# Cross-attention with residual, then top-4 routed experts and a shared expert

A Trainium2 kernel in raw Bass, and a series of changes to it. Each change is traced through the code, then its result is given.

The kernel runs eight pairs of batches through LayerNorm, query projection, attention over 1500 context rows, a second LayerNorm, gating and a shared expert, in loops that each engine runs on its own queue and that overlap neighbouring pairs. VectorE computes a place for every token's four choices, and Pool scatters (token, weight) entries into `entries`, which holds one region of 1024 rows per expert followed by dump rows for the padding partitions. VectorE then builds `plan`, the tile counts and the order of the active experts, and a second set of loops runs one tile of 128 entries at a time. In it SP loads entries into the eight slots of `ring` and weights into two buffers, Pool gathers rows of `h_rows`, TensorE, ScalarE and VectorE compute the expert, and Pool adds `y_sb` into `out`. Named semaphores order the handovers between engines and DMAs, in the loops with counts taken from the pair, turn or tile index.

## The inputs

The reference program's inputs, by name, type and shape:

~~~text
x: float32 [16, 56, 512]
ctx_4096: float32 [16, 1500, 512]
L0_xattn_Wq: float32 [512, 512]
L0_xattn_bq: float32 [512]
L0_xattn_Wk: float32 [512, 512]
L0_xattn_bk: float32 [512]
L0_ffn_gate_w: float32 [16, 512]
L0_ffn_bias: float32 [16]
L0_ffn_Wg: float32 [16, 256, 512]
L0_ffn_Wu: float32 [16, 256, 512]
L0_ffn_Wd: float32 [16, 512, 256]
L0_ffn_Sg: float32 [256, 512]
L0_ffn_Su: float32 [256, 512]
L0_ffn_Sd: float32 [512, 256]
~~~

## The kernel

This version passes the check below.

~~~python
import concourse.bass as bass
from concourse import mybir
from contextlib import ExitStack
import numpy as np
BATCH, TEXT, DIM = 16, 56, 512
CTX = 1500
EXPERTS, INNER, TOPK = 16, 256, 4
P = 128
KD = DIM // P
KI = INNER // P
PAIRS = BATCH // 2
HALF = P // 2
PAIR_TOKENS = 2 * TEXT
TOKENS = BATCH * TEXT
ROW_TILE = 125
ROW_TILES = CTX // ROW_TILE
GROUPS = 3
PER_GROUP = ROW_TILES // GROUPS
CHUNKS = 3
CHUNK = CTX // CHUNKS
SPRAY = 112
SCALE = float(DIM) ** -0.5
EPS = 1e-5
REGION = 1024
TILES_MAX = -(-TOKENS // P)
DUMP = EXPERTS * REGION
RING = 8
WFREE = KD * 2 * INNER + KI * DIM
C_ID, C_TRI, C_IOTA, C_REGION = 0, P, 2 * P, 2 * P + EXPERTS
C_VALID = C_REGION + EXPERTS
C_DUMP = C_VALID + 1
C_STEP = C_DUMP + TOPK
C_TOK = C_STEP + 1
C_THR = C_TOK + 1
C_ALL = C_THR + TILES_MAX
class Chain:
    def __init__(self, eng, sem):
        self.eng, self.sem, self.base, self.n = eng, sem, 0, 0
    def mark(self, ins):
        ins.then_inc(self.sem, 1)
        self.n += 1
    def link(self, ins):
        self.mark(ins)
        self.eng.wait_ge(self.sem, self.base + self.n)
    def body(self, start, i, per):
        self.base, self.n = start + i * per, 0
    def now(self):
        return self.base + self.n
def moe_attention_kernel(nc, x, ctx, ctx_t, wq_t, bq, wk, bk, gate_t, gate_b, experts, shared,
                         consts, entry_init, out):
    fp32, bf16 = mybir.dt.float32, mybir.dt.bfloat16
    i32, u32 = mybir.dt.int32, mybir.dt.uint32
    ALU, ACT, AX = mybir.AluOpType, mybir.ActivationFunctionType, mybir.AxisListType
    h_rows = nc.dram_tensor("h_rows", [TOKENS + P, DIM], fp32, kind="Internal").ap()
    entries = nc.dram_tensor("entries", [DUMP + PAIRS * TOPK * P, 2], i32, kind="Internal").ap()
    x_v = x.rearrange("(r b) t d -> b t r d", b=2)
    nat_v = ctx.rearrange("(r b) (p g c) d -> r g p b (c d)", b=2, g=GROUPS, c=PER_GROUP)
    es = ExitStack()
    with es:
        def sb(name, shape, dt=fp32):
            return es.enter_context(nc.sbuf_tensor(name, shape, dt))
        def sem(name):
            return es.enter_context(nc.semaphore(name))
        ctx_cols = sb("ctx_cols", [P, KD * 2 * CTX])
        ctx_rows = sb("ctx_rows", [P, GROUPS, 2, PER_GROUP * DIM])
        xs = sb("xs", [P, PAIRS, DIM])
        wq_sb = sb("wq_sb", [P, KD, DIM])
        wk_sb = sb("wk_sb", [P, KD, DIM])
        shared_sb = sb("shared_sb", [P, WFREE])
        gate_sb = sb("gate_sb", [P, KD, EXPERTS])
        gate_bias = sb("gate_bias", [P, EXPERTS])
        bq_sb = sb("bq_sb", [P, KD])
        bk_sb = sb("bk_sb", [P, KD])
        cst = sb("cst", [P, C_ALL])
        tri = sb("tri", [P, P], bf16)
        ones = sb("ones", [P, P], bf16)
        zero_rows = sb("zero_rows", [P, DIM])
        neg_half = sb("neg_half", [P, 1])
        xn = sb("xn", [P, DIM])
        xn_t = sb("xn_t", [P, KD, P])
        q_t = sb("q_t", [P, KD, P])
        g_t = sb("g_t", [P, KD, P])
        probs = sb("probs", [P, CTX])
        probs_t = sb("probs_t", [P, ROW_TILES * P])
        h = sb("h", [P, DIM])
        h_t = sb("h_t", [P, KD, P])
        acc = sb("acc", [P, DIM])
        expo = sb("expo", [P, KI, P])
        expo1 = sb("expo1", [P, KI, P])
        recip = sb("recip", [P, KI, P])
        gated = sb("gated", [P, KI, P])
        z = sb("z", [P, KI, P])
        stats = sb("stats", [P, 6])
        mean_var = sb("mean_var", [P, 2])
        var_eps = sb("var_eps", [P, 1])
        rstd = sb("rstd", [P, 1])
        row_max = sb("row_max", [P, 1])
        max_c = sb("max_c", [P, 1])
        exp_bias = sb("exp_bias", [P, 1])
        row_sum = sb("row_sum", [P, 1])
        row_inv = sb("row_inv", [P, 1])
        c_sb = sb("c_sb", [P, 1])
        g_exp = sb("g_exp", [P, EXPERTS])
        g_exp1 = sb("g_exp1", [P, EXPERTS])
        g_sig = sb("g_sig", [P, EXPERTS])
        g_score = sb("g_score", [P, EXPERTS])
        top = sb("top", [P, 8])
        top_i = sb("top_i", [P, 8], u32)
        top_f = sb("top_f", [P, TOPK])
        w_sum = sb("w_sum", [P, 1])
        w_inv = sb("w_inv", [P, 1])
        onehot = sb("onehot", [P, TOPK, EXPERTS])
        picked = sb("picked", [P, EXPERTS])
        mask = sb("mask", [P, EXPERTS], bf16)
        base = sb("base", [P, EXPERTS])
        rank = sb("rank", [P, EXPERTS])
        rank_sel = sb("rank_sel", [P, TOPK, EXPERTS])
        place_f = sb("place_f", [P, TOPK])
        place = sb("place", [P, TOPK], i32)
        dump_at = sb("dump_at", [P, TOPK])
        token = sb("token", [P, 1])
        entry = sb("entry", [P, TOPK, 2], i32)
        cnt = sb("cnt", [1, EXPERTS])
        above = sb("above", [1, EXPERTS, TILES_MAX])
        n_tiles = sb("n_tiles", [1, EXPERTS])
        active = sb("active", [1, EXPERTS])
        incl = sb("incl", [1, EXPERTS])
        excl = sb("excl", [1, EXPERTS])
        turn = sb("turn", [1, EXPERTS, EXPERTS])
        turn_on = sb("turn_on", [1, EXPERTS, EXPERTS])
        turn_n = sb("turn_n", [1, EXPERTS, EXPERTS])
        turn_e = sb("turn_e", [1, EXPERTS, EXPERTS])
        plan_f = sb("plan_f", [1, 2 * EXPERTS + 2])
        plan = sb("plan", [1, 2 * EXPERTS + 2], i32)
        ring = sb("ring", [P, RING, 2], i32)
        take_at = sb("take_at", [P, 1], i32)
        add_at = sb("add_at", [P, 1], i32)
        taken = sb("taken", [P, DIM])
        taken_t = sb("taken_t", [P, KD, P])
        y_sb = sb("y_sb", [P, DIM])
        ident = cst[:, C_ID:C_ID + P]
        iota16 = cst[:, C_IOTA:C_IOTA + EXPERTS]
        region = cst[:, C_REGION:C_REGION + EXPERTS]
        valid = cst[:, C_VALID:C_VALID + 1]
        scores = es.enter_context(nc.psum_tensor("scores", [P, CHUNKS, 512], fp32))
        b3, b4, b5, b6, b7 = (es.enter_context(nc.psum_tensor(n, [P, 512], fp32))
                              for n in ("b3", "b4", "b5", "b6", "b7"))
        x_loaded, c_loaded = sem("x_loaded"), sem("c_loaded")
        wq_loaded, wk_loaded, sh_loaded = sem("wq_loaded"), sem("wk_loaded"), sem("sh_loaded")
        cols_loaded = [sem(f"cols_loaded{k}") for k in range(KD)]
        rows_loaded = [sem(f"rows_loaded{g}") for g in range(GROUPS)]
        cols_used, rows_used = sem("cols_used"), sem("rows_used")
        init_ready, init_stored = sem("init_ready"), sem("init_stored")
        var_ready, rstd_ready, xn_ready = sem("var_ready"), sem("rstd_ready"), sem("xn_ready")
        xt_ready, xnt_ready = sem("xt_ready"), sem("xnt_ready")
        q_ready, qt_ready, g_ready, gt_ready, c_read = (sem("q_ready"), sem("qt_ready"), sem("g_ready"),
                                                       sem("gt_ready"), sem("c_read"))
        scores_ready, bias_ready, probs_ready = sem("scores_ready"), sem("bias_ready"), sem("probs_ready")
        pt_ready, ptt_ready, attended_ready = sem("pt_ready"), sem("ptt_ready"), sem("attended_ready")
        x1_ready, h_ready, ht_ready, htt_ready = sem("x1_ready"), sem("h_ready"), sem("ht_ready"), sem("htt_ready")
        gate_ready, gexp_ready, mask_ready = sem("gate_ready"), sem("gexp_ready"), sem("mask_ready")
        rank_ready, rank_read, entries_ready = sem("rank_ready"), sem("rank_read"), sem("entries_ready")
        entries_stored, h_stored, acc_stored = sem("entries_stored"), sem("h_stored"), sem("acc_stored")
        up_ready, expo_ready, z_ready, y_ready, acc_ready = (sem("up_ready"), sem("expo_ready"), sem("z_ready"),
                                                             sem("y_ready"), sem("acc_ready"))
        plan_ready, entry_loaded, entry_free = sem("plan_ready"), sem("entry_loaded"), sem("entry_free")
        expert_loaded = [sem(f"expert_loaded{i}") for i in range(2)]
        expert_used = [sem(f"expert_used{i}") for i in range(2)]
        gathered, taken_used, tt_ready = sem("gathered"), sem("taken_used"), sem("tt_ready")
        ysb_ready, added = sem("ysb_ready"), sem("added")
        waited = sem("waited")
        dve_step, pool_step = sem("dve_step"), sem("pool_step")
        block = es.enter_context(nc.Block())
        def settle(eng):
            eng.sem_inc(waited, 1)
        expert_w = [ctx_cols[:, i * WFREE:(i + 1) * WFREE] for i in range(2)]
        @block.sync
        def _(sp):
            sp.dma_start(cst[:], consts).then_inc(c_loaded, 16)
            for b in range(2):
                sp.dma_start(xs[HALF * b:HALF * b + TEXT, :, :], x_v[b]).then_inc(x_loaded, 16)
            for b in range(2):
                sp.dma_start(xs[HALF * b + TEXT:HALF * (b + 1), :, :], entry_init[1]).then_inc(x_loaded, 16)
            sp.dma_start(wq_sb[:], wq_t).then_inc(wq_loaded, 16)
            sp.dma_start(bq_sb[:], bq).then_inc(wq_loaded, 16)
            sp.dma_start(wk_sb[:], wk).then_inc(wk_loaded, 16)
            sp.dma_start(bk_sb[:], bk).then_inc(wk_loaded, 16)
            def load_cols(r, k):
                sp.dma_start(ctx_cols[:, k * 2 * CTX:(k + 1) * 2 * CTX],
                             ctx_t[bass.ds(r, 1), k, :, :].rearrange("a p n -> (a p) n")).then_inc(cols_loaded[k], 16)
            def load_rows(r, g):
                v = nat_v[bass.ds(r, 1), g, :, :, :].rearrange("a p b n -> (a p) b n")
                sp.dma_start(ctx_rows[0:SPRAY, g, :, :], v[0:SPRAY]).then_inc(rows_loaded[g], 16)
                sp.dma_start(ctx_rows[SPRAY:ROW_TILE, g, :, :], v[SPRAY:ROW_TILE]).then_inc(rows_loaded[g], 16)
            for k in range(KD):
                load_cols(0, k)
            for g in range(GROUPS):
                load_rows(0, g)
            sp.dma_start(gate_sb[:], gate_t).then_inc(sh_loaded, 16)
            sp.dma_start(gate_bias[:], gate_b.to_broadcast([P, EXPERTS])).then_inc(sh_loaded, 16)
            sp.dma_start(shared_sb[:], shared).then_inc(sh_loaded, 16)
            sp.dma_start(entries[0:DUMP, :].rearrange("(p n) c -> p (n c)", p=P), entry_init[0]).then_inc(init_stored, 16)
            sp.wait_ge(init_ready, 1)
            sp.dma_start(h_rows[TOKENS:TOKENS + P, :], zero_rows[:]).then_inc(init_stored, 16)
            sp.dma_start(out[TOKENS:TOKENS + P, :], zero_rows[:]).then_inc(init_stored, 16)
            with sp.Fori(0, PAIRS - 1) as r:
                for k in range(KD):
                    sp.wait_ge(cols_used, r * KD + (k + 1))
                    load_cols(r + 1, k)
                for g in range(GROUPS):
                    sp.wait_ge(rows_used, r * GROUPS + (g + 1))
                    load_rows(r + 1, g)
            sp.wait_ge(cols_used, KD * PAIRS)
            sp.wait_ge(plan_ready, 1)
            sp.wait_ge(entries_stored, PAIRS * TOPK * 16)
            t = sp.alloc_register("sp_tile")
            sp.reg_mov(t, 0)
            with sp.Fori(0, EXPERTS // 2) as turn2:
                for s in range(2):
                    n = sp.value_load(plan[0:1, bass.ds(turn2 * 2 + s, 1)], min_val=0, max_val=TILES_MAX)
                    e = sp.value_load(plan[0:1, bass.ds(turn2 * 2 + (EXPERTS + s), 1)], min_val=0, max_val=EXPERTS - 1)
                    with sp.If(n > 0):
                        sp.wait_ge(expert_used[s], turn2)
                        sp.dma_start(expert_w[s], experts[bass.ds(e, 1), :, :].rearrange("a p n -> (a p) n")
                                     ).then_inc(expert_loaded[s], 16)
                        settle(sp)
                        with sp.Fori(0, n) as j:
                            tv = sp.snap(t, min_val=0, max_val=EXPERTS * TILES_MAX)
                            free, loaded = sp.snap(tv + 1), sp.snap(tv * 16)
                            slot, at = sp.snap(tv % RING), sp.snap((e * (REGION // P) + j) * P)
                            sp.wait_ge(entry_free, free)
                            settle(sp)
                            sp.wait_ge(entry_loaded, loaded)
                            settle(sp)
                            sp.dma_start(ring[:, bass.ds(slot, 1), :].rearrange("p a c -> p (a c)"),
                                         entries[bass.ds(at, P), :]
                                         ).then_inc(entry_loaded, 16)
                            sp.reg_add(t, t, 1)
        @block.gpsimd
        def _(pool):
            nc.gpsimd.memset(neg_half[:], -0.5).then_inc(pool_step, 1)
            nc.gpsimd.memset(zero_rows[:], 0.0).then_inc(init_ready, 1)
            pool.sem_inc(entry_free, RING)
            pool.wait_ge(pool_step, 1)
            def power(i):
                pool.wait_ge(var_ready, i + 1)
                nc.gpsimd.tensor_tensor(rstd[:], var_eps[:], neg_half[:], ALU.pow).then_inc(rstd_ready, 1)
            def scatter(r):
                pool.wait_ge(entries_ready, r + 1)
                settle(pool)
                for k in range(TOPK):
                    nc.gpsimd.indirect_dma_start(
                        entries[:, :], bass.IndirectOffsetOnAxis(ap=place[:, k:k + 1], axis=0),
                        entry[:, k, :], None).then_inc(entries_stored, 16)
            power(0)
            power(1)
            pool.wait_ge(init_stored, 48)
            with pool.Fori(1, PAIRS - 1) as p:
                power(p * 2)
                power(p * 2 + 1)
                scatter(p - 1)
            power(2 * PAIRS - 2)
            scatter(PAIRS - 2)
            power(2 * PAIRS - 1)
            scatter(PAIRS - 1)
            pool.wait_ge(plan_ready, 1)
            lead = pool.value_load(plan[0:1, 2 * EXPERTS + 1:2 * EXPERTS + 2], min_val=TOKENS * TOPK // P - 2,
                                   max_val=TOKENS * TOPK // P + EXPERTS)
            pool.wait_ge(h_stored, PAIRS * 32)
            pool.wait_ge(acc_stored, PAIRS * 32)
            def gather(t):
                pool.wait_ge(entry_loaded, (t + 1) * 16)
                nc.gpsimd.tensor_copy(take_at[:], ring[:, bass.ds(t % RING, 1), 0]).then_inc(pool_step, 1)
            def gather_start(t):
                pool.wait_ge(taken_used, t)
                settle(pool)
                nc.gpsimd.indirect_dma_start(taken[:], None, h_rows[:, :],
                                             bass.IndirectOffsetOnAxis(ap=take_at[:, 0:1], axis=0)
                                             ).then_inc(gathered, 16)
            def add(t):
                pool.wait_ge(added, t * 16)
                settle(pool)
                nc.gpsimd.indirect_dma_start(out[:, :], bass.IndirectOffsetOnAxis(ap=add_at[:, 0:1], axis=0),
                                             y_sb[:], None, compute_op=ALU.add).then_inc(added, 16)
            def add_index(t):
                nc.gpsimd.tensor_copy(add_at[:], ring[:, bass.ds(t % RING, 1), 0]).then_inc(entry_free, 1)
            def take(t):
                pool.wait_ge(gathered, t * 16)
                gather(t)
                pool.wait_ge(pool_step, t + 2)
                gather_start(t)
            def give(t):
                pool.wait_ge(added, t * 16)
                pool.wait_ge(ysb_ready, t + 1)
                add_index(t)
                pool.wait_ge(entry_free, t + (RING + 1))
                add(t)
            take(0)
            take(1)
            with pool.Fori(0, lead) as t:
                take(t + 2)
                give(t)
            pool.wait_ge(gathered, (lead + 2) * 16)
            gather_start(lead + 2)
            give(lead)
            give(lead + 1)
            pool.wait_ge(added, (lead + 2) * 16)
            pool.wait_ge(gathered, (lead + 3) * 16)
        @block.tensor
        def _(pe):
            def transposes(bank, src):
                for k in range(KD):
                    last = nc.tensor.transpose(bank[:, k * P:(k + 1) * P], src[:, k * P:(k + 1) * P], ident)
                return last
            def x_transpose(p, bank):
                pe.wait_ge(xn_ready, p + 1)
                transposes(bank, xn).then_inc(xt_ready, 1)
            def project(p):
                pe.wait_ge(xnt_ready, p + 1)
                for m in range(KD):
                    for k in range(KD):
                        last = nc.tensor.matmul(b6[:, m * P:(m + 1) * P], wq_sb[:, k, m * P:(m + 1) * P],
                                                xn_t[:, k, :], start=(k == 0), stop=(k == KD - 1))
                last.then_inc(q_ready, 1)
                pe.wait_ge(qt_ready, p + 1)
                for m in range(KD):
                    for k in range(KD):
                        last = nc.tensor.matmul(b7[:, m * P:(m + 1) * P], wk_sb[:, k, m * P:(m + 1) * P],
                                                q_t[:, k, :], start=(k == 0), stop=(k == KD - 1))
                last.then_inc(g_ready, 1)
            def project_bias(p):
                for k in range(KD):
                    last = nc.tensor.matmul(b3[:, 32:33], q_t[:, k, :], bk_sb[:, k:k + 1],
                                            start=(k == 0), stop=(k == KD - 1))
                last.then_inc(g_ready, 1)
            def score(p):
                pe.wait_ge(gt_ready, p + 1)
                pe.wait_ge(probs_ready, p)
                for k in range(KD):
                    pe.wait_ge(cols_loaded[k], (p + 1) * 16)
                    for n in range(CHUNKS):
                        for b in range(2):
                            at = (2 * k + b) * CTX + n * CHUNK
                            last = nc.tensor.matmul(scores[HALF * b:HALF * (b + 1), n, 0:CHUNK],
                                                    g_t[:, k, HALF * b:HALF * (b + 1)],
                                                    ctx_cols[:, at:at + CHUNK],
                                                    start=(k == 0), stop=(k == KD - 1))
                    last.then_inc(cols_used, 1)
            def attend(p):
                pe.wait_ge(probs_ready, p + 1)
                for g in range(GROUPS):
                    bank = (b4, b5)[g % 2]
                    if g == 1:
                        pe.wait_ge(rank_read, p)
                    if g == 2:
                        pe.wait_ge(ptt_ready, p * GROUPS + 1)
                    for c in range(PER_GROUP):
                        at = (g * PER_GROUP + c) * ROW_TILE
                        last = nc.tensor.transpose(bank[0:ROW_TILE, c * P:(c + 1) * P],
                                                   probs[:, at:at + ROW_TILE], ident)
                    last.then_inc(pt_ready, 1)
                for g in range(GROUPS):
                    pe.wait_ge(ptt_ready, p * GROUPS + (g + 1))
                    pe.wait_ge(rows_loaded[g], (p + 1) * 32)
                    for c in range(PER_GROUP):
                        for b in range(2):
                            at = (g * PER_GROUP + c) * P + HALF * b
                            first, end = g + c == 0, g * PER_GROUP + c == ROW_TILES - 1
                            last = nc.tensor.matmul(b3[HALF * b:HALF * (b + 1), :],
                                                    probs_t[0:ROW_TILE, at:at + HALF],
                                                    ctx_rows[0:ROW_TILE, g, b, c * DIM:(c + 1) * DIM],
                                                    start=first, stop=end)
                    last.then_inc(rows_used, 1)
            def h_transpose(r):
                pe.wait_ge(h_ready, r + 1)
                transposes(b4, h).then_inc(ht_ready, 1)
            def gate(r):
                pe.wait_ge(htt_ready, r + 1)
                for k in range(KD):
                    last = nc.tensor.matmul(b3[:, 0:EXPERTS], h_t[:, k, :], gate_sb[:, k, :],
                                            start=(k == 0), stop=(k == KD - 1))
                last.then_inc(gate_ready, 1)
            def ranks(r):
                pe.wait_ge(mask_ready, r + 1)
                nc.tensor.matmul(b5[:, 0:EXPERTS], tri[:], mask[:], start=True, stop=True)
                nc.tensor.matmul(b5[:, EXPERTS:2 * EXPERTS], ones[:], mask[:], start=True, stop=True
                                 ).then_inc(rank_ready, 1)
            def up(w, src_t):
                for i in range(KI):
                    bank = (b6, b7)[i]
                    for half in range(2):
                        for k in range(KD):
                            at = (2 * k + half) * INNER + i * P
                            last = nc.tensor.matmul(bank[:, half * P:(half + 1) * P], w[:, at:at + P],
                                                    src_t[:, k, :], start=(k == 0), stop=(k == KD - 1))
                    last.then_inc(up_ready, 1)
            def down(w, uses):
                for i in range(KI):
                    pe.wait_ge(z_ready, uses * KI + (i + 1))
                    at = KD * 2 * INNER + i * DIM
                    last = nc.tensor.matmul(b3[:, :], z[:, i, :], w[:, at:at + DIM],
                                            start=(i == 0), stop=(i == KI - 1))
                last.then_inc(y_ready, 1)
            def shared_expert(r):
                up(shared_sb, h_t)
                down(shared_sb, r)
            pe.wait_ge(c_loaded, 16)
            x_transpose(0, b5)
            pe.wait_ge(wq_loaded, 32)
            pe.wait_ge(wk_loaded, 32)
            project(0)
            project_bias(0)
            score(0)
            x_transpose(1, b5)
            pe.wait_ge(gt_ready, 1)
            project(1)
            pe.wait_ge(c_read, 1)
            project_bias(1)
            pe.wait_ge(sh_loaded, 48)
            pe.wait_ge(c_read, 2)
            attend(0)
            with pe.Fori(1, PAIRS - 1) as p:
                score(p)
                h_transpose(p - 1)
                x_transpose(p + 1, b5)
                gate(p - 1)
                project(p + 1)
                pe.wait_ge(gexp_ready, p)
                project_bias(p + 1)
                ranks(p - 1)
                pe.wait_ge(gt_ready, p + 2)
                pe.wait_ge(c_read, p + 2)
                shared_expert(p - 1)
                pe.wait_ge(acc_ready, p)
                attend(p)
            last_pair = PAIRS - 1
            score(last_pair)
            h_transpose(last_pair - 1)
            gate(last_pair - 1)
            ranks(last_pair - 1)
            pe.wait_ge(gexp_ready, last_pair)
            attend(last_pair)
            up(shared_sb, h_t)
            pe.wait_ge(x1_ready, PAIRS)
            down(shared_sb, last_pair - 1)
            h_transpose(last_pair)
            pe.wait_ge(acc_ready, last_pair)
            gate(last_pair)
            ranks(last_pair)
            pe.wait_ge(gexp_ready, PAIRS)
            shared_expert(last_pair)
            def tile_transpose(t):
                pe.wait_ge(gathered, (t + 1) * 16)
                transposes(b4, taken).then_inc(taken_used, 1)
            pe.wait_ge(plan_ready, 1)
            t = pe.alloc_register("pe_tile")
            pe.reg_mov(t, 0)
            tile_transpose(0)
            with pe.Fori(0, EXPERTS // 2) as turn2:
                for s in range(2):
                    n = pe.value_load(plan[0:1, bass.ds(turn2 * 2 + s, 1)], min_val=0, max_val=TILES_MAX)
                    with pe.If(n > 0):
                        pe.wait_ge(expert_loaded[s], (turn2 + 1) * 16)
                        settle(pe)
                        with pe.Fori(0, n) as j:
                            tv = pe.snap(t, min_val=0, max_val=EXPERTS * TILES_MAX)
                            pe.wait_ge(tt_ready, tv + 1)
                            up(expert_w[s], taken_t)
                            tile_transpose(tv + 1)
                            pe.wait_ge(acc_ready, PAIRS)
                            pe.wait_ge(ysb_ready, tv)
                            down(expert_w[s], tv + PAIRS)
                            pe.reg_add(t, t, 1)
                        pe.wait_ge(y_ready, pe.snap(t, min_val=0, max_val=EXPERTS * TILES_MAX) + PAIRS)
                        pe.sem_inc(expert_used[s], 1)
        @block.scalar
        def _(act):
            def copy_x_t(p, bank):
                act.wait_ge(xt_ready, p + 1)
                nc.scalar.copy(xn_t[:].rearrange("p k n -> p (k n)"), bank[:, :]).then_inc(xnt_ready, 1)
            def copy_g_t(p):
                act.wait_ge(g_ready, 2 * p + 1)
                nc.scalar.copy(g_t[:].rearrange("p k n -> p (k n)"), b7[:, :]).then_inc(gt_ready, 1)
            def softmax(p):
                act.wait_ge(bias_ready, p + 1)
                nc.scalar.activation(probs[:].rearrange("p (n c) -> p n c", n=CHUNKS), scores[:, :, 0:CHUNK],
                                     ACT.Exp, bias=exp_bias[:], scale=SCALE, accum_out=row_sum[:]
                                     ).then_inc(probs_ready, 1)
            def copy_probs_t(p):
                for g in range(GROUPS):
                    act.wait_ge(pt_ready, p * GROUPS + (g + 1))
                    nc.scalar.copy(probs_t[0:ROW_TILE, g * PER_GROUP * P:(g + 1) * PER_GROUP * P],
                                   (b4, b5)[g % 2][0:ROW_TILE, :]).then_inc(ptt_ready, 1)
            def copy_h_t(r):
                act.wait_ge(ht_ready, r + 1)
                nc.scalar.copy(h_t[:].rearrange("p k n -> p (k n)"), b4[:, :]).then_inc(htt_ready, 1)
            def store_pair(r, src, dst, done):
                for b in range(2):
                    act.dma_start(dst[bass.ds(r * PAIR_TOKENS + b * TEXT, TEXT), :],
                                  src[HALF * b:HALF * b + TEXT, :]).then_inc(done, 16)
            def gate_exp(r):
                act.wait_ge(gate_ready, r + 1)
                nc.scalar.activation(g_exp[:], b3[:, 0:EXPERTS], ACT.Exp, scale=-1.0).then_inc(gexp_ready, 1)
            def up_exp(uses):
                for i in range(KI):
                    act.wait_ge(up_ready, uses * KI + (i + 1))
                    nc.scalar.activation(expo[:, i, :], (b6, b7)[i][:, 0:P], ACT.Exp, scale=-1.0
                                         ).then_inc(expo_ready, 1)
            copy_x_t(0, b5)
            copy_g_t(0)
            copy_x_t(1, b5)
            softmax(0)
            copy_g_t(1)
            copy_probs_t(0)
            with act.Fori(1, PAIRS - 1) as p:
                act.wait_ge(h_ready, p)
                store_pair(p - 1, h, h_rows, h_stored)
                copy_h_t(p - 1)
                copy_x_t(p + 1, b5)
                gate_exp(p - 1)
                softmax(p)
                copy_g_t(p + 1)
                up_exp(p - 1)
                copy_probs_t(p)
                act.wait_ge(acc_ready, p)
                store_pair(p - 1, acc, out, acc_stored)
            last_pair = PAIRS - 1
            act.wait_ge(h_ready, last_pair)
            store_pair(last_pair - 1, h, h_rows, h_stored)
            copy_h_t(last_pair - 1)
            gate_exp(last_pair - 1)
            softmax(last_pair)
            copy_probs_t(last_pair)
            up_exp(last_pair - 1)
            act.wait_ge(h_ready, PAIRS)
            store_pair(last_pair, h, h_rows, h_stored)
            copy_h_t(last_pair)
            act.wait_ge(acc_ready, last_pair)
            store_pair(last_pair - 1, acc, out, acc_stored)
            gate_exp(last_pair)
            up_exp(last_pair)
            act.wait_ge(acc_ready, PAIRS)
            store_pair(last_pair, acc, out, acc_stored)
            act.wait_ge(plan_ready, 1)
            total = act.value_load(plan[0:1, 2 * EXPERTS:2 * EXPERTS + 1], min_val=TOKENS * TOPK // P,
                                   max_val=TOKENS * TOPK // P + EXPERTS)
            def copy_taken_t(t):
                act.wait_ge(taken_used, t + 1)
                nc.scalar.copy(taken_t[:].rearrange("p k n -> p (k n)"), b4[:, :]).then_inc(tt_ready, 1)
            copy_taken_t(0)
            with act.Fori(0, total) as t:
                up_exp(t + PAIRS)
                copy_taken_t(t + 1)
                act.wait_ge(y_ready, t + (PAIRS + 1))
                act.wait_ge(added, t * 16)
                act.wait_ge(entry_loaded, (t + 1) * 16)
                nc.scalar.activation(y_sb[:], b3[:, :], ACT.Copy,
                                     scale=ring[:, bass.ds(t % RING, 1), 1].bitcast(fp32)).then_inc(ysb_ready, 1)
        @block.vector
        def _(dve):
            ch = Chain(dve, dve_step)
            def normalise(i, src, dst, done):
                settle(dve)
                ch.link(nc.vector.bn_stats(stats[:], src))
                settle(dve)
                ch.link(nc.vector.bn_aggr(mean_var[:], stats[:]))
                nc.vector.tensor_scalar_add(var_eps[:], mean_var[:, 1:2], EPS).then_inc(var_ready, 1)
                dve.wait_ge(rstd_ready, i + 1)
                nc.vector.tensor_scalar(dst[:], src, mean_var[:, 0:1], rstd[:], ALU.subtract, ALU.mult
                                        ).then_inc(done, 1)
            def pair_x(p):
                return xs[:, bass.ds(p, 1), :].rearrange("p a n -> p (a n)")
            def norm_x(p, i):
                if not isinstance(p, int) or p > 0:
                    dve.wait_ge(xt_ready, p)
                normalise(i, pair_x(p), xn, xn_ready)
            def finish_attention(r, i):
                dve.wait_ge(probs_ready, r + 1)
                ch.link(nc.vector.reciprocal(row_inv[:], row_sum[:]))
                dve.wait_ge(rows_used, (r + 1) * GROUPS)
                nc.vector.scalar_tensor_tensor(pair_x(r), b3[:, :], row_inv[:], pair_x(r), ALU.mult, ALU.add
                                               ).then_inc(x1_ready, 1)
                dve.wait_ge(x1_ready, r + 1)
                dve.wait_ge(h_stored, r * 32)
                dve.wait_ge(ht_ready, r)
                normalise(i, pair_x(r), h, h_ready)
            def score_max(p):
                dve.wait_ge(cols_used, (p + 1) * KD)
                ch.link(nc.vector.reduce_max(row_max[:], scores[:, :, 0:CHUNK], axis=AX.XY))
                dve.wait_ge(c_read, p + 1)
                ch.link(nc.vector.tensor_scalar(max_c[:], row_max[:], c_sb[:], -SCALE, ALU.add, ALU.mult))
                nc.vector.scalar_tensor_tensor(exp_bias[:], c_sb[:], SCALE, max_c[:], ALU.mult, ALU.add
                                               ).then_inc(bias_ready, 1)
            def add_q_bias(p):
                dve.wait_ge(q_ready, p + 1)
                nc.vector.tensor_tensor(q_t[:], b6[:, :].rearrange("p (k n) -> p k n", k=KD),
                                        bq_sb[:].unsqueeze(2).to_broadcast([P, KD, P]), ALU.add
                                        ).then_inc(qt_ready, 1)
            def read_c(p):
                dve.wait_ge(g_ready, 2 * p + 2)
                dve.wait_ge(bias_ready, p)
                nc.vector.tensor_copy(c_sb[:], b3[:, 32:33]).then_inc(c_read, 1)
            def route(r):
                dve.wait_ge(gexp_ready, r + 1)
                ch.link(nc.vector.tensor_scalar_add(g_exp1[:], g_exp[:], 1.0))
                ch.link(nc.vector.reciprocal(g_sig[:], g_exp1[:]))
                ch.link(nc.vector.tensor_tensor(g_score[:], g_sig[:], gate_bias[:], ALU.add))
                settle(dve)
                ch.link(nc.vector.max(top[:], g_score[:]))
                settle(dve)
                ch.link(nc.vector.max_index(top_i[:], top[:], g_score[:]))
                ch.mark(nc.vector.reduce_sum(w_sum[:], top[:, 0:TOPK], axis=AX.X))
                ch.link(nc.vector.tensor_copy(top_f[:], top_i[:, 0:TOPK]))
                ch.link(nc.vector.tensor_tensor(onehot[:], iota16.unsqueeze(1).to_broadcast([P, TOPK, EXPERTS]),
                                                top_f[:].unsqueeze(2).to_broadcast([P, TOPK, EXPERTS]),
                                                ALU.is_equal))
                ch.link(nc.vector.reduce_sum(picked[:], onehot[:].rearrange("p k e -> p e k"), axis=AX.X))
                nc.vector.tensor_scalar(mask[:], picked[:], valid, None, ALU.mult).then_inc(mask_ready, 1)
                ch.link(nc.vector.tensor_scalar_add(w_inv[:], w_sum[:], 1e-20))
                ch.link(nc.vector.reciprocal(w_sum[:], w_inv[:]))
                dve.wait_ge(entries_stored, r * (TOPK * 16))
                nc.vector.tensor_scalar(entry[:, :, 1].bitcast(fp32), top[:, 0:TOPK], w_sum[:], None, ALU.mult)
            def enter(r):
                dve.wait_ge(rank_ready, r + 1)
                nc.vector.tensor_tensor(rank[:], b5[:, 0:EXPERTS], base[:], ALU.add)
                ch.mark(nc.vector.tensor_tensor(base[:], b5[:, EXPERTS:2 * EXPERTS], base[:], ALU.add))
                ch.link(nc.vector.tensor_copy(entry[:, :, 0], token[:].to_broadcast([P, TOPK])))
                ch.link(nc.vector.tensor_tensor(rank_sel[:], onehot[:],
                                                rank[:].unsqueeze(1).to_broadcast([P, TOPK, EXPERTS]), ALU.mult))
                ch.link(nc.vector.reduce_sum(place_f[:], rank_sel[:], axis=AX.X))
                nc.vector.scalar_tensor_tensor(place[:], place_f[:], valid, dump_at[:], ALU.mult, ALU.add
                                               ).then_inc(entries_ready, 1)
                nc.vector.tensor_scalar(dump_at[:], dump_at[:], cst[:, C_STEP:C_STEP + 1], None, ALU.add)
                nc.vector.tensor_scalar_add(token[:], token[:], float(PAIR_TOKENS)).then_inc(rank_read, 1)
            def silu_times_up(uses):
                for i in range(KI):
                    bank = (b6, b7)[i]
                    dve.wait_ge(expo_ready, uses * KI + (i + 1))
                    ch.link(nc.vector.tensor_scalar_add(expo1[:, i, :], expo[:, i, :], 1.0))
                    ch.link(nc.vector.reciprocal(recip[:, i, :], expo1[:, i, :]))
                    ch.link(nc.vector.tensor_tensor(gated[:, i, :], bank[:, 0:P], recip[:, i, :], ALU.mult))
                    nc.vector.tensor_tensor(z[:, i, :], bank[:, P:2 * P], gated[:, i, :], ALU.mult
                                            ).then_inc(z_ready, 1)
            def add_shared(r):
                dve.wait_ge(y_ready, r + 1)
                dve.wait_ge(acc_stored, r * 32)
                nc.vector.tensor_tensor(acc[:], b3[:, :], pair_x(r), ALU.add).then_inc(acc_ready, 1)
            dve.wait_ge(c_loaded, 16)
            nc.vector.tensor_copy(tri[:], cst[:, C_TRI:C_TRI + P])
            nc.vector.memset(ones[:], 1.0)
            nc.vector.tensor_copy(base[:], region)
            nc.vector.tensor_copy(dump_at[:], cst[:, C_DUMP:C_DUMP + TOPK])
            ch.link(nc.vector.tensor_copy(token[:], cst[:, C_TOK:C_TOK + 1]))
            dve.wait_ge(x_loaded, 64)
            dve.wait_ge(wq_loaded, 32)
            norm_x(0, 0)
            add_q_bias(0)
            read_c(0)
            norm_x(1, 1)
            score_max(0)
            add_q_bias(1)
            read_c(1)
            dve.wait_ge(sh_loaded, 48)
            def body(p):
                finish_attention(p - 1, p * 2)
                if not isinstance(p, int):
                    norm_x(p + 1, p * 2 + 1)
                score_max(p)
                route(p - 1)
                if not isinstance(p, int):
                    add_q_bias(p + 1)
                    read_c(p + 1)
                enter(p - 1)
            start, per = ch.now(), 28
            with dve.Fori(1, PAIRS - 1) as p:
                ch.body(start, p - 1, per)
                body(p)
                silu_times_up(p - 1)
                add_shared(p - 1)
                assert ch.n == per, ch.n
            last_pair = PAIRS - 1
            ch.base, ch.n = start + (PAIRS - 2) * per, 0
            body(last_pair)
            finish_attention(last_pair, 2 * PAIRS - 1)
            silu_times_up(last_pair - 1)
            add_shared(last_pair - 1)
            route(last_pair)
            enter(last_pair)
            dve.wait_ge(rank_read, PAIRS)
            ch.link(nc.vector.tensor_tensor(cnt[:], base[0:1, :], region[0:1, :], ALU.subtract))
            ch.link(nc.vector.tensor_tensor(above[:], cnt[:].unsqueeze(2).to_broadcast([1, EXPERTS, TILES_MAX]),
                                            cst[0:1, C_THR:C_ALL].unsqueeze(1).to_broadcast([1, EXPERTS, TILES_MAX]),
                                            ALU.is_gt))
            ch.link(nc.vector.reduce_sum(n_tiles[:], above[:], axis=AX.X))
            ch.mark(nc.vector.reduce_sum(plan_f[0:1, 2 * EXPERTS:2 * EXPERTS + 1], n_tiles[:], axis=AX.X))
            ch.link(nc.vector.tensor_scalar_min(active[:], n_tiles[:], 1.0))
            ch.link(nc.vector.tensor_tensor_scan(incl[:], cst[0:1, C_ID:C_ID + 1].to_broadcast([1, EXPERTS]),
                                                 active[:], 0.0, ALU.mult, ALU.add))
            ch.link(nc.vector.tensor_tensor(excl[:], incl[:], active[:], ALU.subtract))
            wide = [1, EXPERTS, EXPERTS]
            ch.link(nc.vector.tensor_tensor(turn[:], excl[:].unsqueeze(1).to_broadcast(wide),
                                            iota16[0:1, :].unsqueeze(2).to_broadcast(wide), ALU.is_equal))
            ch.link(nc.vector.tensor_tensor(turn_on[:], turn[:], active[:].unsqueeze(1).to_broadcast(wide), ALU.mult))
            ch.mark(nc.vector.tensor_tensor(turn_n[:], turn_on[:], n_tiles[:].unsqueeze(1).to_broadcast(wide), ALU.mult))
            ch.link(nc.vector.tensor_tensor(turn_e[:], turn_on[:], iota16[0:1, :].unsqueeze(1).to_broadcast(wide),
                                            ALU.mult))
            ch.mark(nc.vector.tensor_scalar_add(plan_f[0:1, 2 * EXPERTS + 1:], plan_f[0:1, 2 * EXPERTS:2 * EXPERTS + 1], -2.0))
            ch.mark(nc.vector.reduce_sum(plan_f[0:1, 0:EXPERTS], turn_n[:], axis=AX.X))
            ch.link(nc.vector.reduce_sum(plan_f[0:1, EXPERTS:2 * EXPERTS], turn_e[:], axis=AX.X))
            nc.vector.tensor_copy(plan[:], plan_f[:]).then_inc(plan_ready, 1)
            silu_times_up(last_pair)
            add_shared(last_pair)
            dve.wait_ge(plan_ready, 1)
            total = dve.value_load(plan[0:1, 2 * EXPERTS:2 * EXPERTS + 1], min_val=TOKENS * TOPK // P,
                                   max_val=TOKENS * TOPK // P + EXPERTS)
            start, per = ch.now(), 3 * KI
            with dve.Fori(0, total) as t:
                ch.body(start, t, per)
                silu_times_up(t + PAIRS)
                assert ch.n == per
def _constants():
    q = np.arange(P)
    c = np.zeros((P, C_ALL), np.float32)
    c[:, C_ID:C_ID + P] = np.eye(P)
    c[:, C_TRI:C_TRI + P] = q[:, None] < q[None, :]
    c[:, C_IOTA:C_IOTA + EXPERTS] = np.arange(EXPERTS)
    c[:, C_REGION:C_REGION + EXPERTS] = np.arange(EXPERTS) * REGION
    real = (q % HALF) < TEXT
    c[:, C_VALID] = real
    for k in range(TOPK):
        c[:, C_DUMP + k] = np.where(real, 0, DUMP + k * P + q)
    c[:, C_STEP] = np.where(real, 0, TOPK * P)
    c[:, C_TOK] = (q // HALF) * TEXT + np.minimum(q % HALF, TEXT - 1)
    c[:, C_THR:C_ALL] = np.arange(TILES_MAX) * P
    lists = np.zeros((P, DUMP // P, 2), np.int32)
    lists[:, :, 0] = TOKENS + np.arange(DUMP // P)[None, :] % P
    return c, lists.reshape(P, -1), np.zeros((HALF - TEXT, PAIRS, DIM), np.float32)
def kernel(**inputs):
    import concourse.bacc as _bacc
    from concourse.bass_utils import run_bass_kernel_spmd as _run
    a = {k: np.asarray(v) for k, v in inputs.items()}
    ctx = a["ctx_4096"]
    ctx_t = ctx.reshape(PAIRS, 2, ROW_TILE, ROW_TILES, KD, P).transpose(0, 4, 5, 1, 3, 2)
    def split(w):
        return w.reshape(KD, P, -1).transpose(1, 0, 2)
    def expert(wg, wu, wd):
        gu = np.stack([wg.swapaxes(-1, -2), wu.swapaxes(-1, -2)], -2)
        lead = gu.shape[:-3]
        gu = np.moveaxis(gu.reshape(*lead, KD, P, 2 * INNER), -3, -2).reshape(*lead, P, -1)
        dn = wd.swapaxes(-1, -2).reshape(*lead, KI, P, DIM)
        dn = np.moveaxis(dn, -3, -2).reshape(*lead, P, -1)
        return np.concatenate([gu, dn], -1)
    c, lists, pad = _constants()
    arrays = {
        "x": a["x"], "ctx": ctx, "ctx_t": ctx_t.reshape(PAIRS, KD, P, 2 * CTX),
        "wq_t": split(a["L0_xattn_Wq"].T), "bq": a["L0_xattn_bq"].reshape(KD, P).T,
        "wk": split(a["L0_xattn_Wk"]), "bk": a["L0_xattn_bk"].reshape(KD, P).T,
        "gate_t": split(a["L0_ffn_gate_w"].T), "gate_b": a["L0_ffn_bias"].reshape(1, EXPERTS),
        "experts": expert(a["L0_ffn_Wg"], a["L0_ffn_Wu"], a["L0_ffn_Wd"]),
        "shared": expert(a["L0_ffn_Sg"], a["L0_ffn_Su"], a["L0_ffn_Sd"]),
        "consts": c, "lists": lists, "pad": pad,
    }
    nc = _bacc.Bacc("TRN2", target_bir_lowering=False, num_devices=1)
    ins, aps = {}, {}
    for name, v in arrays.items():
        v = np.ascontiguousarray(v)
        ins[f"in_{name}"] = v
        aps[name] = nc.dram_tensor(f"in_{name}", v.shape, mybir.dt.from_np(v.dtype), kind="ExternalInput").ap()
    out = nc.dram_tensor("out_0", [TOKENS + P, DIM], mybir.dt.float32, kind="ExternalOutput").ap()
    moe_attention_kernel(nc, aps["x"], aps["ctx"], aps["ctx_t"], aps["wq_t"], aps["bq"], aps["wk"], aps["bk"],
                         aps["gate_t"], aps["gate_b"], aps["experts"], aps["shared"], aps["consts"],
                         (aps["lists"], aps["pad"]), out)
    r = _run(nc, [ins], core_ids=[0])
    return np.asarray(r.results[0]["out_0"])[:TOKENS].reshape(BATCH, TEXT, DIM)
~~~

## The check

Each version is built for the chip and then run in the instruction-level simulator with its race detector on. The run must end, and the outputs must be finite and agree with the reference within bounds. A version can fail by a data race (a PSUM bank conflict among them), a semaphore race, a deadlock, NaN or inf, wrong values, a read of memory that it has not written, or a refusal by the build. The simulator fills memory that was never written with NaN and refuses most reads of bytes that still belong to an earlier tile.

## Change 1, to the kernel above

~~~diff
--- before.py
+++ after.py
@@ -29,8 +29,7 @@
 C_ID, C_TRI, C_IOTA, C_REGION = 0, P, 2 * P, 2 * P + EXPERTS
 C_VALID = C_REGION + EXPERTS
 C_DUMP = C_VALID + 1
-C_STEP = C_DUMP + TOPK
-C_TOK = C_STEP + 1
+C_TOK = C_DUMP + TOPK
 C_THR = C_TOK + 1
 C_ALL = C_THR + TILES_MAX
 class Chain:
@@ -630,7 +629,7 @@
                 ch.link(nc.vector.reduce_sum(place_f[:], rank_sel[:], axis=AX.X))
                 nc.vector.scalar_tensor_tensor(place[:], place_f[:], valid, dump_at[:], ALU.mult, ALU.add
                                                ).then_inc(entries_ready, 1)
-                nc.vector.tensor_scalar(dump_at[:], dump_at[:], cst[:, C_STEP:C_STEP + 1], None, ALU.add)
+                nc.vector.tensor_scalar_add(dump_at[:], dump_at[:], float(TOPK * P))
                 nc.vector.tensor_scalar_add(token[:], token[:], float(PAIR_TOKENS)).then_inc(rank_read, 1)
             def silu_times_up(uses):
                 for i in range(KI):
@@ -729,7 +728,6 @@
     c[:, C_VALID] = real
     for k in range(TOPK):
         c[:, C_DUMP + k] = np.where(real, 0, DUMP + k * P + q)
-    c[:, C_STEP] = np.where(real, 0, TOPK * P)
     c[:, C_TOK] = (q // HALF) * TEXT + np.minimum(q % HALF, TEXT - 1)
     c[:, C_THR:C_ALL] = np.arange(TILES_MAX) * P
     lists = np.zeros((P, DUMP // P, 2), np.int32)
~~~

The change drops the C_STEP column from the constants and advances dump_at by the immediate TOPK * P in every row after each pair. Two things are to be checked: whether dump_at is, in each row where valid is 1, the offset that place needs for every pair, and whether the cst columns from C_TOK to C_ALL agree between the kernel and _constants.

In enter, place is place_f times valid plus dump_at, and place_f already holds the start of the expert's region plus the rank inside it. _constants fills the C_DUMP columns with 0 where real is true, so a row with valid 1 needs dump_at at 0 for every pair. `nc.vector.tensor_scalar_add(dump_at[:], dump_at[:], float(TOPK * P))` adds 512 in all 128 rows after each pair. For pair r a real row therefore writes its entry at region + rank + 512 * r.

The columns from C_TOK to C_ALL come from the same module names in the kernel's slices and in _constants, so they agree.

With REGION at 1024, pair 1's entries land 512 rows too far and pair 2's land in the next expert's region or, for expert 15, in the dump rows. The largest index of a real row is at most 15 * 1024 + 895 + 7 * 512 = 19839, and the padding rows reach 20479 as before. Both stay below the 20480 rows of entries, so no access leaves the tensor. base and n_tiles do not move, so SP still reads tiles from rank 0 of each region. Tokens after pair 0 miss their experts or meet wrong ones, and out holds wrong sums.

Verdict: it gives wrong values.

Result: the version gave wrong values.

~~~text
output 0 (16, 56, 512): relative error 6.395e-01 (under 2e-2 is asked for); farthest at (4, 11, 158): 4.571868419647217 for -1.66865873336792
~~~

## Change 2, to the kernel above

~~~diff
--- before.py
+++ after.py
@@ -729,7 +729,6 @@
     c[:, C_VALID] = real
     for k in range(TOPK):
         c[:, C_DUMP + k] = np.where(real, 0, DUMP + k * P + q)
-    c[:, C_STEP] = np.where(real, 0, TOPK * P)
     c[:, C_TOK] = (q // HALF) * TEXT + np.minimum(q % HALF, TEXT - 1)
     c[:, C_THR:C_ALL] = np.arange(TILES_MAX) * P
     lists = np.zeros((P, DUMP // P, 2), np.int32)
~~~

The change stops filling the C_STEP column in _constants, so that column keeps the zeros of np.zeros while enter still adds it to dump_at. Two things are to be checked: whether scatters of successive pairs that write the same dump rows of entries are ordered by entries_stored and entries_ready, and whether the dump rows named within one pair are distinct and never read into ring.

With C_STEP at zero, the 16 padding rows keep dump_at at DUMP + k * 128 + q for all eight pairs, so every pair scatters to the same dump rows. scatter(r) starts behind `pool.wait_ge(entries_ready, r + 1)`. VectorE makes that increment in enter(r), after route(r) has passed `dve.wait_ge(entries_stored, r * (TOPK * 16))`. No scatter of pair r is issued before that, so 64 * r is reached only by the full 16 from each of the 4 * r earlier scatters. The DMA page of the Trainium skill states that the full count means the data has landed, so pair r writes a dump row only after pair r - 1 has.

Within a pair, k runs over 0 to 3 and q stays below 128, so DUMP + k * 128 + q names each dump row once. SP reads `entries[bass.ds(at, P), :]` with at = (e * 8 + j) * 128, e at most 15 and j at most 6, so the last row read is 16255, below DUMP = 16384. Rows with valid 1 had a step of 0 before too, so their places and the output keep their values.

Verdict: it passes the check.

Result: the version passed the check.

## Change 3, to the kernel above

~~~diff
--- before.py
+++ after.py
@@ -291,7 +291,6 @@
                 gather_start(t)
             def give(t):
                 pool.wait_ge(added, t * 16)
-                pool.wait_ge(ysb_ready, t + 1)
                 add_index(t)
                 pool.wait_ge(entry_free, t + (RING + 1))
                 add(t)
~~~

The change removes from give the wait for ysb_ready to reach t + 1, ahead of add_index and add. Two things are to be checked: whether the scatter in add reads y_sb only after the ScalarE activation of tile t has written it, and whether the entry_free increment in add_index lets SP refill a ring slot only after that activation has read its scale there.

y_sb has one writer, the activation in ScalarE's last loop, and one reader, the scatter in add. Before give(0), Pool runs take(2), which waits for taken_used at 2, the end of tile_transpose(1). give(0) then waits for added at 0, runs add_index(0), waits for entry_free at 9, which add_index(0) itself supplies, and issues the scatter. On TensorE, down for tile 0 stands behind tile_transpose(1). ScalarE still has copy_taken_t(1) and the wait for y_ready at 9 ahead of its first y_sb write. No line places that write before the scatter, so the scatter of tile 0 reads y_sb while nothing has been written there.

The second place loses its guard too. add_index(0) raises entry_free to 9, which is what SP awaits before loading tile 8 into slot 0, and add_index(0) no longer stands behind activation 0's read of its scale from that slot. Any fault there needs eight earlier loads and SP's turn at tile 8, while the unwritten y_sb is met in the first give.

Verdict: it reads memory that it has not written, or goes out of bounds.

Result: the version read memory that it had not written, or went out of bounds.

~~~text
RuntimeError: Attempt to read data for sbuf tensor y_sb (id: 82) accessed memory that's uninitialized
~~~
